# A change to a kernel

A Trainium2 kernel in Tile for eight cores. Each change is traced through the code before it is run; then its result is given, and at the end why.

## The inputs

From the reference program:

~~~python
kernel_name = 'mk_pixart_seq_d1_seqx_r2_222b25'
~~~

The reference program's inputs, by name, type and shape, before any split over the cores:

~~~text
x: bfloat16 [16, 256, 512]
cond_1024: bfloat16 [16, 512]
ctx_1024: bfloat16 [16, 256, 512]
L0_xcond_ln1_w: bfloat16 [1024, 512]
L0_xcond_ln1_b: bfloat16 [1024]
L0_xcond_ln2_w: bfloat16 [1024, 512]
L0_xcond_ln2_b: bfloat16 [1024]
L0_xcond_ln3_w: bfloat16 [1024, 512]
L0_xcond_ln3_b: bfloat16 [1024]
L0_xcond_qkv_w: bfloat16 [1536, 512]
L0_xcond_sa_out_w: bfloat16 [512, 512]
L0_xcond_q_w: bfloat16 [512, 512]
L0_xcond_k_w: bfloat16 [512, 512]
L0_xcond_v_w: bfloat16 [512, 512]
L0_xcond_ca_out_w: bfloat16 [512, 512]
L0_xcond_ffn_w1: bfloat16 [2048, 512]
L0_xcond_ffn_b1: bfloat16 [2048]
L0_xcond_ffn_w2: bfloat16 [512, 2048]
L0_xcond_ffn_b2: bfloat16 [512]
~~~

## The kernel

This version passes the check below.

~~~python
import math
from contextlib import ExitStack
import ml_dtypes
import numpy as np
import concourse.bass as bass
import concourse.tile as tile
from concourse import mybir
from concourse.kernels.custom_comms.operand import get_peer_info
from concourse.libnrt import PhysicalAddress
from concourse.replica_groups import logical_to_physical_core_id
BF = mybir.dt.bfloat16
F32 = mybir.dt.float32
ACT = mybir.ActivationFunctionType
ALU = mybir.AluOpType
AX = mybir.AxisListType
CORES = ("core_a", "core_b", "hbm")
P = "L0_xcond_"
GROUP = [list(range(8))]
D = 512
SCALE = 1.0 / math.sqrt(32)
SLOW = (mybir.EngineType.PE, mybir.EngineType.Activation, mybir.EngineType.DVE)
SWAP = [(i + 16) % 32 for i in range(32)]
def input_shard_spec() -> dict[str, tuple]:
    s = (CORES, None)
    t = (("core_a", "core_b"), "hbm")
    return {
        "x": (CORES, None, None),
        "ctx_1024": (CORES, None, None),
        P + "ln1_w": s,
        P + "ln2_w": s,
        P + "ln3_w": s,
        P + "ln1_b": (CORES,),
        P + "ln2_b": (CORES,),
        P + "ln3_b": (CORES,),
        P + "sa_out_w": t,
        P + "q_w": t,
        P + "k_w": t,
        P + "v_w": t,
        P + "ca_out_w": t,
        P + "ffn_w1": s,
        P + "ffn_w2": t,
    }
def _tables():
    d = np.arange(128) % 32
    inv = 1.0 / 10000.0 ** ((d % 16) / 16.0)
    ang = np.arange(256)[None, :] * inv[:, None]
    sgn = np.where(d < 16, -1.0, 1.0)[:, None]
    sel = np.zeros((128, 4, 128))
    for g in range(4):
        sel[d == g, g, :] = 1.0
    t = np.concatenate([np.eye(128), sel.reshape(128, 512), np.cos(ang), sgn * np.sin(ang)], axis=1)
    return np.ascontiguousarray(t.astype(ml_dtypes.bfloat16))
def chip_core(arm, rank):
    logical = arm.logical - arm.logical % 8 + rank
    return PhysicalAddress.from_phys(logical_to_physical_core_id(logical, arm.node_id_4), node_id=arm.node_id_4)
def weave(*seqs):
    items = []
    for s, seq in enumerate(seqs):
        n = len(seq)
        items += [((i + 0.5) / n, s, i) for i in range(n)]
    for _, s, i in sorted(items):
        seqs[s][i]()
def kernel(tc: tile.TileContext, ins: dict, outs: list) -> None:
    nc = tc.nc
    out = outs[0]
    W = {k[len(P):]: v for k, v in ins.items() if k.startswith(P)}
    x_in, cond, ctx = ins["x"], ins["cond_1024"], ins["ctx_1024"]
    tab_dram = nc.inline_tensor(_tables(), name="tables")
    es = ExitStack()
    with es:
        cp = es.enter_context(tc.tile_pool(name="cp", bufs=1))
        wk = es.enter_context(tc.tile_pool(name="wk", bufs=2))
        psS = es.enter_context(tc.tile_pool(name="psS", bufs=2, space=bass.MemoryType.PSUM))
        psM = es.enter_context(tc.tile_pool(name="psM", bufs=3, space=bass.MemoryType.PSUM))
        psO = es.enter_context(tc.tile_pool(name="psO", bufs=1, space=bass.MemoryType.PSUM))
        ld_es = ExitStack()
        ld = ld_es.enter_context(tc.tile_pool(name="ld", bufs=1))
        tab = cp.tile([128, 640], BF, name="tab")
        cs = cp.tile([128, 512], BF, name="cs")
        ident = tab[:, 0:128]
        cosT, sinT = cs[:, 0:256], cs[:, 256:512]
        e_sb = cp.tile([16, D], BF, name="e_sb")
        lnw = ld.tile([128, 3, D], BF, name="lnw")
        lnb = cp.tile([1, 3, 128], BF, name="lnb")
        xb = cp.tile([128, 4, D], BF, name="xb")
        qkvn = ld.tile([128, 12, D], BF, name="qkvn")
        shn = ld.tile([128, 5, 256], BF, name="shn")
        ctb = ld.tile([128, 4, D], BF, name="ctb")
        w1n = ld.tile([128, 2, D], BF, name="w1n")
        w2n = ld.tile([128, 1024], BF, name="w2n")
        b1n = cp.tile([16, 128], BF, name="b1n")
        b2n = cp.tile([1, D], BF, name="b2n")
        qkv_v = W["qkv_w"].rearrange("(n p) d -> p n d", p=128)
        nc.scalar.preload_act_table_set("natural_log_exp_and_others")
        xv = x_in.rearrange("b (h p) d -> b p h d", p=128)
        nc.sync.dma_start(out=lnw[:, 0, :], in_=W["ln1_w"][:, :])
        nc.scalar.dma_start(out=tab[:, 0:128], in_=tab_dram[:, 0:128])
        nc.sync.dma_start(out=e_sb[:], in_=cond[:, :])
        nc.scalar.dma_start(out=lnb[:, 0, :], in_=W["ln1_b"][None, :])
        nc.sync.dma_start(out=xb[:, 0:2, :], in_=xv[0])
        for i in range(2):
            nc.sync.dma_start(out=qkvn[:, 4 * i:4 * i + 4, :], in_=qkv_v[:, 4 * i:4 * i + 4, :])
        def late_loads(after):
            def load(out, in_):
                d = nc.sync.dma_start(out=out, in_=in_)
                tc.add_manual_dep(d.ins, after.ins.name, mybir.DependencyInfo(
                    mybir.DependencyClass.Sync, mybir.DependencyReason.DATA), reason="exchange first")
            load(xb[:, 2:4, :], xv[1])
            load(qkvn[:, 8:12, :], qkv_v[:, 8:12, :])
            load(cs[:], tab_dram[:, 640:1152])
            for i, n in enumerate(("k_w", "v_w", "sa_out_w", "q_w")):
                load(shn[:, i, :], W[n][:, :])
            for i in (1, 2):
                load(lnw[:, i, :], W[f"ln{i + 1}_w"][:, :])
                load(lnb[:, i, :], W[f"ln{i + 1}_b"][None, :])
            load(ctb[:], ctx.rearrange("b (h p) d -> p (b h) d", p=128))
            load(shn[:, 4, :], W["ca_out_w"][:, :])
            load(w1n[:], W["ffn_w1"].rearrange("(n p) d -> p n d", p=128))
            load(w2n[:], W["ffn_w2"][:, :])
            load(b1n[:], W["ffn_b1"].rearrange("(n p) -> n p", p=128))
            load(b2n[:], W["ffn_b2"][None, :])
            load(tab[:, 128:640], tab_dram[:, 128:640])
        ones = cp.tile([1, 128], BF, name="ones")
        nc.vector.memset(ones[:], 1.0)
        nhalf = cp.tile([128, 2], F32, name="nhalf")
        nc.gpsimd.memset(nhalf[:], -0.5)
        epst = cp.tile([128, 1], F32, name="epst")
        nc.vector.memset(epst[:], 1e-5)
        def evac(eng, out_, in_):
            if eng == "a":
                nc.scalar.copy(out=out_, in_=in_)
            elif eng == "v":
                nc.vector.tensor_copy(out_, in_)
            else:
                nc.any.tensor_copy(out_, in_)
        def gather(dst, src):
            with tc.collective(replica_groups=GROUP, shared_outs=[dst], sems=1) as cc:
                (recv,) = cc.sems
                inc = cc.remote_dma_broadcast_einops(dst, src, remote_sem=recv, repeat="R p f -> S p R f")
                cc.wait_inc(recv, inc, acquire=[dst])
        def to_root(dst, src, stream):
            with tc.collective(replica_groups=GROUP, shared_outs=[dst], sems=1, stream=stream) as cc:
                (recv,) = cc.sems
                for arm in tc.SwitchCoreId([mybir.EngineType.Pool]):
                    rank, root = arm.logical % 8, chip_core(arm, 0)
                    if rank:
                        peer = get_peer_info(arm.pa, root)
                        cc.remote_dma(dst[:, rank - 1, :], src, remote_sem=recv, pid=peer.peer_pid,
                                      routing_id=peer.peer_routing_id, dma_engine_mask=peer.peer_dma_mask)
                    else:
                        cc.wait_entry_barrier(synchronizes=[dst])
                        inc = sum(get_peer_info(chip_core(arm, r), root).peer_dma_mask.bit_count() for r in range(1, 8))
                        cc.wait_inc(recv, inc, acquire=[dst])
        gb = cp.tile([128, 3, 16], F32, name="gb")
        eT = cp.tile([128, 4, 16], BF, name="eT")
        id32 = cp.tile([16, 16], F32, name="id32")
        sent = []
        def cond_T():
            t_ps = psM.tile([128, 4, 16], BF, name="t_ps", tag="m")
            for k in range(4):
                nc.tensor.transpose(t_ps[:, k, :], e_sb[:, k * 128:(k + 1) * 128], ident[0:16, 0:16])
            evac("v", eT[:], t_ps[:])
        def ada_send(lo, n):
            lnT = ld.tile([128, n, 4, 128], BF, name=f"lnT{lo}")
            for i in range(n):
                t_ps = psM.tile([128, 4, 128], BF, name="t_ps", tag="m")
                for k in range(4):
                    nc.tensor.transpose(t_ps[:, k, :], lnw[:, lo + i, k * 128:(k + 1) * 128], ident)
                evac("x", lnT[:, i, :, :], t_ps[:])
            g_ps = psM.tile([16, n, 128], F32, name="g_ps", tag="m")
            for k in range(4):
                nc.tensor.matmul(g_ps[:], eT[:, k, :], lnT[:, :, k, :], start=(k == 0), stop=False)
            nc.tensor.matmul(g_ps[:], ones[:, 0:16], lnb[:, lo:lo + n, :], start=False, stop=True)
            g_own = cp.tile([16, n * 128], F32, name=f"g_own{lo}")
            sent.append(nc.vector.tensor_copy(g_own[:], g_ps[:].rearrange("p a b -> p (a b)")))
            g_all = cp.tile([16, n * 128], F32, name=f"g_all{lo}")
            with tc.collective(replica_groups=GROUP, shared_outs=[g_all[:]], sems=1) as cc:
                (recv,) = cc.sems
                inc = cc.remote_dma_broadcast_einops(
                    g_all[:], g_own[:], remote_sem=recv, rearrange="R (S b) c -> S (R b) c")
                cc.wait_inc(recv, inc, acquire=[g_all[:]])
            return g_all
        def ada_recv(g_all, lo, n):
            gt_ps = psM.tile([128, n, 16], F32, name="gt_ps", tag="m")
            for i in range(n):
                nc.tensor.transpose(gt_ps[:, i, :], g_all[:, i * 128:(i + 1) * 128], id32[:])
            nc.vector.tensor_scalar(out=gb[:, lo:lo + n, 0:8], in0=gt_ps[:, :, 0:8], scalar1=1.0, scalar2=None,
                                    op0=ALU.add)
            nc.vector.tensor_copy(gb[:, lo:lo + n, 8:16], gt_ps[:, :, 8:16])
        qkvT = cp.tile([128, 12, 4, 128], BF, name="qkvT")
        def qkv_T(r):
            t_ps = psS.tile([128, 2, 8, 128], BF, name="t_ps", tag="s")
            for u in range(2):
                for i in range(8):
                    c = 4 * r + 2 * u + i // 4
                    nc.tensor.transpose(t_ps[:, u, i, :], qkvn[:, c, (i % 4) * 128:(i % 4 + 1) * 128], ident)
                evac("va"[u], qkvT[:, 4 * r + 2 * u:4 * r + 2 * u + 2, :, :].rearrange("p a b c -> p (a b) c"),
                     t_ps[:, u, :, :])
        def transposed(dst, src, n, eng):
            t_ps = psM.tile([128, 8, 128], BF, name="t_ps", tag="m")
            for k in range(n):
                nc.tensor.transpose(t_ps[:, k, :], src[:, k * 128:(k + 1) * 128], ident)
            evac(eng, dst, t_ps[:, 0:n, :].rearrange("p a b -> p (a b)"))
        s1 = ld.tile([128, 1024], BF, name="s1")
        s2 = ld.tile([128, 1280], BF, name="s2")
        s3 = ld.tile([128, 1024], BF, name="s3")
        E1 = cp.tile([128, 8, 1024], BF, name="E1")
        E2 = cp.tile([128, 8, 1280], BF, name="E2")
        E3 = cp.tile([128, 8, 1024], BF, name="E3")
        E2w = E2[:, :, 256:1280].rearrange("p r (u k j) -> p r u k j", u=2, k=4)
        b1 = cp.tile([128, 16], F32, name="b1")
        def blk_of(E, c0):
            return lambda t, k: E[:, 2 * t + k // 2, c0 + 128 * (k % 2):c0 + 128 * (k % 2) + 128]
        def rhs_of(E, c0, n=2):
            return lambda k: E[:, k // n::2, c0 + 128 * (k % n):c0 + 128 * (k % n) + 128]
        wk_blk, wv_rhs, wo_rhs, wq_blk = blk_of(E1, 0), rhs_of(E1, 256), rhs_of(E1, 512), blk_of(E1, 768)
        wc_rhs, w2_rhs = rhs_of(E2, 0), rhs_of(E3, 0, 8)
        def layernorm(xs, b, i, box, rs, ne="v", me="vv"):
            def start():
                box["mv"] = wk.tile([128, 2, 2], F32, name="mv")
            def stats(h):
                st = wk.tile([128, 6], F32, name="st")
                nc.vector.bn_stats(st[:], xs(h))
                nc.vector.bn_aggr(box["mv"][:, h, :], st[:])
            def rstd():
                r = box["rstd"] = wk.tile([128, 2], F32, name="rstd")
                v = wk.tile([128, 2], F32, name="v")
                if rs == "a":
                    nc.scalar.activation(v[:], box["mv"][:, :, 1], ACT.Ln, bias=epst[:])
                    nc.scalar.activation(r[:], v[:], ACT.Exp, scale=-0.5)
                else:
                    nc.gpsimd.tensor_scalar(out=v[:], in0=box["mv"][:, :, 1], scalar1=1e-5, scalar2=None, op0=ALU.add)
                    nc.gpsimd.tensor_tensor(out=r[:], in0=v[:], in1=nhalf[:], op=ALU.pow)
                if ne == "a":
                    n = box["nb"] = wk.tile([128, 2], F32, name="nb")
                    nc.vector.scalar_tensor_tensor(out=n[:], in0=box["mv"][:, :, 0], scalar=-1.0, in1=r[:],
                                                   op0=ALU.mult, op1=ALU.mult)
            def norm(h):
                xn = wk.tile([128, D], BF, name="xn")
                if ne == "v":
                    nc.vector.tensor_scalar(out=xn[:], in0=xs(h), scalar1=box["mv"][:, h, 0:1],
                                            scalar2=box["rstd"][:, h:h + 1], op0=ALU.subtract, op1=ALU.mult)
                else:
                    nc.scalar.activation(xn[:], xs(h), ACT.Identity, bias=box["nb"][:, h:h + 1],
                                         scale=box["rstd"][:, h:h + 1])
                if h == 0:
                    box["t"] = psM.tile([128, 4, 256], BF, name="t_ps", tag="m")
                for k in range(4):
                    nc.tensor.transpose(box["t"][:, k, h * 128:(h + 1) * 128], xn[:, k * 128:(k + 1) * 128], ident)
            def mod(k):
                if k == 0:
                    box["xnT"] = wk.tile([128, 4, 256], BF, name="xnT")
                sc = gb[:, i, 2 * k + b:2 * k + b + 1]
                sh = gb[:, i, 8 + 2 * k + b:8 + 2 * k + b + 1]
                if me[k % 2] == "a":
                    nc.scalar.activation(box["xnT"][:, k, :], box["t"][:, k, :], ACT.Identity, bias=sh, scale=sc)
                else:
                    nc.vector.tensor_scalar(out=box["xnT"][:, k, :], in0=box["t"][:, k, :], scalar1=sc, scalar2=sh,
                                            op0=ALU.mult, op1=ALU.add)
            pre = [start] + [lambda h=h: stats(h) for h in range(2)] + [rstd]
            pre += [lambda h=h: norm(h) for h in range(2)]
            return pre, [lambda k=k: mod(k) for k in range(4)]
        def proj_rope(dst, src, blk):
            def part(t2):
                ps = psM.tile([128, 2, 256], F32, name="ps", tag="m")
                for u in range(2):
                    for k in range(4):
                        nc.tensor.matmul(ps[:, u, :], blk(2 * t2 + u, k), src()[:, k, :], start=(k == 0), stop=(k == 3))
                raw = wk.tile([128, 2, 256], BF, name="raw")
                nc.scalar.copy(out=raw[:], in_=ps[:])
                sw = wk.tile([128, 2, 256], BF, name="sw")
                nc.vector.stream_shuffle(sw[:].rearrange("p a b -> p (a b)").bitcast(F32),
                                         raw[:].rearrange("p a b -> p (a b)").bitcast(F32), SWAP)
                ra = wk.tile([128, 2, 256], BF, name="ra")
                nc.vector.tensor_mul(ra[:], raw[:], cosT[:, None, :].to_broadcast([128, 2, 256]))
                nc.vector.tensor_mul(sw[:], sw[:], sinT[:, None, :].to_broadcast([128, 2, 256]))
                nc.vector.tensor_add(dst()[:, 2 * t2:2 * t2 + 2, :], ra[:], sw[:])
            return [lambda t2=t2: part(t2) for t2 in range(2)]
        def proj_v(dst, src, rhs):
            def part(h):
                ps = psM.tile([128, D], F32, name="ps", tag="m")
                for k in range(4):
                    nc.tensor.matmul(ps[:], src()[:, k, h * 128:(h + 1) * 128], rhs(k), start=(k == 0), stop=(k == 3))
                evac("x", dst[:, h, :, 0:32], ps[:].rearrange("p (h d) -> p h d", h=16))
            return [lambda h=h: part(h) for h in range(2)]
        def rows(j):
            return slice(32 * j, 32 * j + 32)
        def att_max(qT, kT, nm, box):
            def part(g):
                s = [psS.tile([128, 2, 512], F32, name="s", tag="s") for _ in range(2)]
                for h in range(2):
                    for j in range(4):
                        nc.tensor.matmul(s[j // 2][:, j % 2, h * 256:(h + 1) * 256],
                                         qT()[rows(j), g, h * 128:(h + 1) * 128], kT()[rows(j), g, :],
                                         start=True, stop=True)
                for jp in range(2):
                    c0 = 64 * jp + g
                    nc.vector.tensor_reduce(
                        out=nm[:, :, c0:c0 + 33:32].rearrange("p h j -> p j h"),
                        in_=s[jp][:].rearrange("p j (h k) -> p j h k", h=2), axis=AX.X, op=ALU.max, negate=True)
            def fin():
                t_ps = psM.tile([128, 256], BF, name="t_ps", tag="m")
                for h in range(2):
                    nc.tensor.transpose(t_ps[:, h * 128:(h + 1) * 128], nm[:, h, :], ident)
                box["nmT"] = wk.tile([128, 256], BF, name="nmT")
                evac("x", box["nmT"][:], t_ps[:])
            return [lambda g=g: part(g) for g in range(4)] + [fin]
        def att_exp(qT, kT, v, box, eng, oT, rzs=None):
            shift = rzs is None
            def scores(g):
                if g == 0:
                    box["o"] = wk.tile([128, 2, D], BF, name="o_sb")
                s = [psS.tile([128, 2, 512], F32, name="s", tag="s") for _ in range(2)]
                for j in range(4 if shift else 0):
                    nc.tensor.matmul(s[j // 2][:, j % 2, :], tab[rows(j), 128 + 128 * g:256 + 128 * g],
                                     box["nmT"][rows(j), None, :].to_broadcast([32, 2, 256]), start=True, stop=False)
                for h in range(2):
                    for j in range(4):
                        nc.tensor.matmul(s[j // 2][:, j % 2, h * 256:(h + 1) * 256],
                                         kT()[rows(j), g, h * 128:(h + 1) * 128], qT()[rows(j), g, :],
                                         start=not shift, stop=not shift or h == 1)
                for jp in range(2):
                    pT = box[g, jp] = wk.tile([128, 2, 2, 256], BF, name="pT", bufs=4)
                    nc.scalar.activation(pT[:].rearrange("p a b c -> p (a b c)"), s[jp][:].rearrange("p a b -> p (a b)"),
                                         ACT.Exp, scale=SCALE)
            def values(g):
                o_ps = psO.tile([128, 2, 4, 33], F32, name="o_ps")
                for j in range(4):
                    for qh in range(2):
                        for h in range(2):
                            nc.tensor.matmul(o_ps[:, qh, j, :], box[g, j // 2][:, j % 2, h, qh * 128:(qh + 1) * 128],
                                             v[:, h, 4 * g + j, :], start=(h == 0), stop=(h == 1))
                rz = rzs[:, g] if rzs is not None else wk.tile([128, 2, 4], F32, name="rz")
                nc.vector.reciprocal(rz[:], o_ps[:, :, :, 32])
                nc.vector.tensor_mul(box["o"][:, :, g * 128:(g + 1) * 128].rearrange("p q (j d) -> p q j d", j=4),
                                     o_ps[:, :, :, 0:32], rz[:].unsqueeze(3).to_broadcast([128, 2, 4, 32]))
            def fin():
                t_ps = psM.tile([128, 4, 256], BF, name="t_ps", tag="m")
                for qh in range(2):
                    for k in range(4):
                        nc.tensor.transpose(t_ps[:, k, qh * 128:(qh + 1) * 128], box["o"][:, qh, k * 128:(k + 1) * 128],
                                            ident)
                evac(eng, oT[:], t_ps[:])
            seq = [lambda: scores(0)]
            for g in range(1, 4):
                seq += [lambda g=g: scores(g), lambda g=g: values(g - 1)]
            return seq + [lambda: values(3), fin]
        def out_proj(dst, oT, rhs, res):
            def part(h):
                ps = psM.tile([128, D], F32, name="ps", tag="m")
                for k in range(4):
                    nc.tensor.matmul(ps[:], oT[:, k, h * 128:(h + 1) * 128], rhs(k), start=(k == 0), stop=(k == 3))
                nc.vector.tensor_add(dst[:, h, :], ps[:], res(h))
            return [lambda h=h: part(h) for h in range(2)]
        def ctx_kv(b, k_dst, v_dst):
            box = {}
            def tr(h):
                if h == 0:
                    box["t"] = psM.tile([128, 4, 256], BF, name="t_ps", tag="m")
                for k in range(4):
                    nc.tensor.transpose(box["t"][:, k, h * 128:(h + 1) * 128], ctb[:, 2 * b + h, k * 128:(k + 1) * 128],
                                        ident)
                if h == 1:
                    box["c"] = wk.tile([128, 4, 256], BF, name="cT")
                    evac("x", box["c"][:], box["t"][:])
            src = lambda: box["c"]
            return ([lambda h=h: tr(h) for h in range(2)] + proj_rope(lambda: k_dst, src, wk_blk)
                    + proj_v(v_dst, src, wv_rhs))
        def ffn1(b, box, direct):
            def start():
                box["h"] = wk.tile([128, 16, 256], BF, name="hT")
            def part(f):
                ps = psM.tile([128, 256], F32, name="ps", tag="m")
                for k in range(4):
                    nc.tensor.matmul(ps[:], E2w[:, f // 2, f % 2, k, :], box["xnT"][:, k, :], start=(k == 0), stop=(k == 3))
                if direct:
                    nc.scalar.activation(box["h"][:, f, :], ps[:], ACT.Gelu, bias=b1[:, f:f + 1])
                else:
                    nc.vector.tensor_scalar(out=box["h"][:, f, :], in0=ps[:], scalar1=b1[:, f:f + 1], scalar2=None,
                                            op0=ALU.add)
            return [start] + [lambda f=f: part(f) for f in range(16)]
        def gelu(box):
            def part(c):
                v = box["h"][:, 4 * c:4 * c + 4, :]
                nc.scalar.activation(v, v, ACT.Gelu)
            return [lambda c=c: part(c) for c in range(4)]
        out_v = out.rearrange("(r b) (h p) d -> b h p r d", b=2, h=2)
        def ffn2(b, box):
            def part(h, q):
                if q == 0:
                    box["f2"] = psM.tile([128, D], F32, name="ps", tag="m")
                for f in range(4 * q, 4 * q + 4):
                    nc.tensor.matmul(box["f2"][:], box["h"][:, f, h * 128:(h + 1) * 128], w2_rhs(f), start=(f == 0),
                                     stop=False)
                if q == 3:
                    nc.tensor.matmul(box["f2"][:], ones[:], b2n[:], start=False, stop=True)
                    y = wk.tile([128, D], BF, name="y")
                    nc.vector.tensor_add(y[:], box["f2"][:], x2[b][:, h, :])
                    ya = yas[(2 * b + h) % 2]
                    nc.sync.dma_start(out=out_v[b, h][:, 0, :], in_=y[:])
                    to_root(ya[:], y[:], f"y{b}{h}")
                    nc.sync.dma_start(out=out_v[b, h][:, 1:8, :], in_=ya[:])
            return [lambda h=h, q=q: part(h, q) for h in range(2) for q in range(4)]
        vS, vC, kS, kC, qS, qC, nm, x1, x2, oTs = ([] for _ in range(10))
        for b in range(2):
            for lst, nme in ((vS, "vS"), (vC, "vC")):
                t = cp.tile([128, 2, 16, 33], BF, name=f"{nme}{b}")
                nc.gpsimd.memset(t[:, :, :, 32:33], 1.0)
                lst.append(t)
            t = cp.tile([128, 2, 128], BF, name=f"nm{b}")
            nc.gpsimd.memset(t[:], 0.0)
            nm.append(t)
            for lst, nme in ((kS, "kS"), (kC, "kC"), (qS, "qS"), (qC, "qC"), (oTs, "oT")):
                lst.append(cp.tile([128, 4, 256], BF, name=f"{nme}{b}"))
            x1.append(cp.tile([128, 2, D], F32, name=f"x1_{b}"))
            x2.append(cp.tile([128, 2, D], F32, name=f"x2_{b}"))
        rzS = cp.tile([128, 2, 4, 2, 4], F32, name="rzS")
        flag = cp.tile([1, 1], mybir.dt.int32, name="flag")
        onec = cp.tile([128, 1], F32, name="onec")
        nc.gpsimd.memset(onec[:], 1.0)
        def check():
            z = rzS[:].rearrange("p b g q j -> p (b g q j)")
            cl = wk.tile([128, 64], F32, name="cl")
            nc.vector.tensor_scalar(out=cl[:], in0=z, scalar1=1e-20, scalar2=1e20, op0=ALU.max, op1=ALU.min)
            nc.vector.tensor_tensor(out=cl[:], in0=cl[:], in1=z, op=ALU.not_equal)
            f_ps = psM.tile([1, 64], F32, name="f_ps", tag="m")
            nc.tensor.matmul(f_ps[:], onec[:], cl[:], start=True, stop=True)
            n = wk.tile([1, 1], F32, name="n")
            nc.vector.tensor_reduce(out=n[:], in_=f_ps[:], axis=AX.X, op=ALU.add)
            nc.vector.tensor_copy(flag[:], n[:])
        def run(seq):
            for t in seq:
                t()
        L = [{} for _ in range(2)]
        S = [{} for _ in range(2)]
        C = [{} for _ in range(2)]
        F = [{} for _ in range(2)]
        def qkv(b):
            src = lambda: L[b]["xnT"]
            return (proj_rope(lambda: qS[b], src, lambda t, k: qkvT[:, t, k, :])
                    + proj_rope(lambda: kS[b], src, lambda t, k: qkvT[:, 4 + t, k, :])
                    + proj_v(vS[b], src, lambda k: qkvT[:, 8:12, k, :]))
        xs1 = lambda b: (lambda h: xb[:, 2 * b + h, :])
        xs2 = lambda b: (lambda h: x1[b][:, h, :])
        xs3 = lambda b: (lambda h: x2[b][:, h, :])
        max_s = lambda b: att_max(lambda: qS[b], lambda: kS[b], nm[b], S[b])
        max_c = lambda b: att_max(lambda: qC[b], lambda: kC[b], nm[b], C[b])
        exp_s = lambda b, z: att_exp(lambda: qS[b], lambda: kS[b], vS[b], S[b], "x", oTs[b], z)
        exp_c = lambda b: att_exp(lambda: qC[b], lambda: kC[b], vC[b], C[b], "x", oTs[b])
        def post1(b, ne="v", me="vv"):
            pre, mod = layernorm(xs2(b), b, 1, L[b], "a", ne, me)
            return (out_proj(x1[b], oTs[b], wo_rhs, xs1(b)) + pre + mod
                    + proj_rope(lambda: qC[b], lambda: L[b]["xnT"], wq_blk))
        op2 = [out_proj(x2[b], oTs[b], wc_rhs, xs2(b)) for b in range(2)]
        ln1 = [layernorm(xs1(b), b, 0, L[b], "a") for b in range(2)]
        ln3 = [layernorm(xs3(0), 0, 2, F[0], "a", "a", "aa"), layernorm(xs3(1), 1, 2, F[1], "p", "v", "vv")]
        cond_T()
        g1 = ada_send(0, 1)
        late_loads(sent[0])
        nc.vector.tensor_copy(id32[:], ident[0:16, 0:16])
        run(ln1[0][0])
        qkv_T(0)
        qkv_T(1)
        ada_recv(g1, 0, 1)
        run(ln1[0][1])
        qkv_T(2)
        transposed(s1[:], shn[:, 0:4, :].rearrange("p a b -> p (a b)"), 8, "x")
        gather(E1[:], s1[:])
        run(qkv(0))
        run(ln1[1][0] + ln1[1][1])
        g2 = ada_send(1, 2)
        def sends():
            def bias1():
                t_ps = psM.tile([128, 16], BF, name="t_ps", tag="m")
                nc.tensor.transpose(t_ps[:], b1n[:], ident[0:16, 0:16])
                nc.vector.tensor_copy(b1[:], t_ps[:])
            return [lambda: transposed(s2[:, 0:256], shn[:, 4, :], 2, "x"),
                    lambda: transposed(s2[:, 256:1280], w1n[:].rearrange("p a b -> p (a b)"), 8, "x"),
                    lambda: gather(E2[:], s2[:]),
                    lambda: transposed(s3[:], w2n[:], 8, "x"),
                    lambda: gather(E3[:], s3[:]), bias1]
        weave(exp_s(0, rzS[:, 0]), qkv(1) + sends())
        ada_recv(g2, 1, 2)
        e1 = exp_s(1, rzS[:, 1])
        weave(e1[:5], post1(0), ctx_kv(0, kC[0], vC[0]))
        weave(e1[5:], max_c(0))
        weave(exp_c(0), post1(1) + [check] + ctx_kv(1, kC[1], vC[1]))
        bad = nc.values_load(flag[0:1, 0:1], engines=SLOW, min_val=0, max_val=8192)
        with tc.If(bad != 0, preferred_fallthrough_block=False):
            for b in range(2):
                run(max_s(b) + exp_s(b, None) + post1(b))
            run(max_c(0) + exp_c(0))
        ld_es.close()
        ff = es.enter_context(tc.tile_pool(name="ff", bufs=2, reuse_waits="tile"))
        yas = [ff.tile([128, 7, D], BF, name=f"ya{i}") for i in range(2)]
        for t in yas:
            nc.gpsimd.memset(t[:], 0.0)
        f2 = ffn2(0, F[0])
        weave(max_c(1), op2[0] + ln3[0][0] + ln3[0][1] + ffn1(0, F[0], True))
        weave(exp_c(1), f2[:4])
        weave(op2[1] + ln3[1][0] + ln3[1][1], f2[4:])
        run(ffn1(1, F[1], True))
        run(ffn2(1, F[1]))
~~~

## The check

Each version is built for the chip and then run in the instruction-level simulator with its race detector on. The run must end, and the outputs must be finite and agree with the reference within bounds. A version can fail by a data race, a semaphore race, a deadlock, NaN or inf, wrong values, a read of memory that it has not written, or a refusal by the build. The simulator fills memory that was never written with NaN and refuses most reads of bytes that still belong to an earlier tile. Tile gives a tile its slot at its first write; tiles of one tag take their slots in the order in which the code first writes them, while other ready work may be reordered; a deadlock over slots is found when the kernel is built.

## Change 1, to the kernel above

~~~diff
--- before.py
+++ after.py
@@ -53,13 +53,17 @@
 def chip_core(arm, rank):
     logical = arm.logical - arm.logical % 8 + rank
     return PhysicalAddress.from_phys(logical_to_physical_core_id(logical, arm.node_id_4), node_id=arm.node_id_4)
-def weave(*seqs):
+def weave(tc, *seqs):
     items = []
-    for s, seq in enumerate(seqs):
-        n = len(seq)
-        items += [((i + 0.5) / n, s, i) for i in range(n)]
-    for _, s, i in sorted(items):
-        seqs[s][i]()
+    for n, entry in enumerate(seqs):
+        seq, lo, hi, pr = (*entry, 0)[:4] if isinstance(entry, tuple) else (entry, 0.0, 1.0, 0)
+        items += [(lo + (hi - lo) * (i + 0.5) / len(seq), n, i, t, pr) for i, t in enumerate(seq)]
+    for *_, t, pr in sorted(items, key=lambda x: x[:3]):
+        if pr:
+            with tc.high_priority(pr):
+                t()
+        else:
+            t()
 def kernel(tc: tile.TileContext, ins: dict, outs: list) -> None:
     nc = tc.nc
     out = outs[0]
@@ -260,14 +264,14 @@
             pre = [start] + [lambda h=h: stats(h) for h in range(2)] + [rstd]
             pre += [lambda h=h: norm(h) for h in range(2)]
             return pre, [lambda k=k: mod(k) for k in range(4)]
-        def proj_rope(dst, src, blk):
+        def proj_rope(dst, src, blk, ev="a"):
             def part(t2):
                 ps = psM.tile([128, 2, 256], F32, name="ps", tag="m")
                 for u in range(2):
                     for k in range(4):
                         nc.tensor.matmul(ps[:, u, :], blk(2 * t2 + u, k), src()[:, k, :], start=(k == 0), stop=(k == 3))
                 raw = wk.tile([128, 2, 256], BF, name="raw")
-                nc.scalar.copy(out=raw[:], in_=ps[:])
+                evac(ev, raw[:], ps[:])
                 sw = wk.tile([128, 2, 256], BF, name="sw")
                 nc.vector.stream_shuffle(sw[:].rearrange("p a b -> p (a b)").bitcast(F32),
                                          raw[:].rearrange("p a b -> p (a b)").bitcast(F32), SWAP)
@@ -285,44 +289,52 @@
             return [lambda h=h: part(h) for h in range(2)]
         def rows(j):
             return slice(32 * j, 32 * j + 32)
-        def att_max(qT, kT, nm, box):
-            def part(g):
-                s = [psS.tile([128, 2, 512], F32, name="s", tag="s") for _ in range(2)]
+        def att_max(qT, kT, nm, box, n=4):
+            def part(g, js):
+                s = {jp: psS.tile([128, 2, 512], F32, name="s", tag="s") for jp in sorted({j // 2 for j in js})}
                 for h in range(2):
-                    for j in range(4):
+                    for j in js:
                         nc.tensor.matmul(s[j // 2][:, j % 2, h * 256:(h + 1) * 256],
                                          qT()[rows(j), g, h * 128:(h + 1) * 128], kT()[rows(j), g, :],
                                          start=True, stop=True)
-                for jp in range(2):
+                for jp, t in s.items():
                     c0 = 64 * jp + g
                     nc.vector.tensor_reduce(
                         out=nm[:, :, c0:c0 + 33:32].rearrange("p h j -> p j h"),
-                        in_=s[jp][:].rearrange("p j (h k) -> p j h k", h=2), axis=AX.X, op=ALU.max, negate=True)
+                        in_=t[:].rearrange("p j (h k) -> p j h k", h=2), axis=AX.X, op=ALU.max, negate=True)
             def fin():
                 t_ps = psM.tile([128, 256], BF, name="t_ps", tag="m")
                 for h in range(2):
                     nc.tensor.transpose(t_ps[:, h * 128:(h + 1) * 128], nm[:, h, :], ident)
                 box["nmT"] = wk.tile([128, 256], BF, name="nmT")
                 evac("x", box["nmT"][:], t_ps[:])
-            return [lambda g=g: part(g) for g in range(4)] + [fin]
-        def att_exp(qT, kT, v, box, eng, oT, rzs=None):
+            def one(g, j):
+                s = psM.tile([128, 2, 256], F32, name="s1", tag="m")
+                for h in range(2):
+                    nc.tensor.matmul(s[:, h, :], qT()[rows(j), g, h * 128:(h + 1) * 128], kT()[rows(j), g, :],
+                                     start=True, stop=True)
+                nc.vector.tensor_reduce(out=nm[:, :, 32 * j + g], in_=s[:], axis=AX.X, op=ALU.max, negate=True)
+            if n == 1:
+                return [lambda g=g, j=j: one(g, j) for g in range(4) for j in range(4)] + [fin]
+            return [lambda g=g, i=i: part(g, range(i, i + n)) for g in range(4) for i in range(0, 4, n)] + [fin]
+        def att_exp(qT, kT, v, box, eng, oT, rzs=None, n=4):
             shift = rzs is None
-            def scores(g):
-                if g == 0:
+            def scores(g, js):
+                if g == 0 and js[0] == 0:
                     box["o"] = wk.tile([128, 2, D], BF, name="o_sb")
-                s = [psS.tile([128, 2, 512], F32, name="s", tag="s") for _ in range(2)]
-                for j in range(4 if shift else 0):
+                s = {jp: psS.tile([128, 2, 512], F32, name="s", tag="s") for jp in sorted({j // 2 for j in js})}
+                for j in js if shift else ():
                     nc.tensor.matmul(s[j // 2][:, j % 2, :], tab[rows(j), 128 + 128 * g:256 + 128 * g],
                                      box["nmT"][rows(j), None, :].to_broadcast([32, 2, 256]), start=True, stop=False)
                 for h in range(2):
-                    for j in range(4):
+                    for j in js:
                         nc.tensor.matmul(s[j // 2][:, j % 2, h * 256:(h + 1) * 256],
                                          kT()[rows(j), g, h * 128:(h + 1) * 128], qT()[rows(j), g, :],
                                          start=not shift, stop=not shift or h == 1)
-                for jp in range(2):
+                for jp, t in s.items():
                     pT = box[g, jp] = wk.tile([128, 2, 2, 256], BF, name="pT", bufs=4)
-                    nc.scalar.activation(pT[:].rearrange("p a b c -> p (a b c)"), s[jp][:].rearrange("p a b -> p (a b)"),
-                                         ACT.Exp, scale=SCALE)
+                    box["last"] = nc.scalar.activation(pT[:].rearrange("p a b c -> p (a b c)"),
+                                                       t[:].rearrange("p a b -> p (a b)"), ACT.Exp, scale=SCALE)
             def values(g):
                 o_ps = psO.tile([128, 2, 4, 33], F32, name="o_ps")
                 for j in range(4):
@@ -341,16 +353,22 @@
                         nc.tensor.transpose(t_ps[:, k, qh * 128:(qh + 1) * 128], box["o"][:, qh, k * 128:(k + 1) * 128],
                                             ident)
                 evac(eng, oT[:], t_ps[:])
-            seq = [lambda: scores(0)]
-            for g in range(1, 4):
-                seq += [lambda g=g: scores(g), lambda g=g: values(g - 1)]
+            seq = []
+            for g in range(4):
+                seq += [lambda g=g, i=i: scores(g, range(i, i + n)) for i in range(0, 4, n)]
+                if g:
+                    seq.append(lambda g=g: values(g - 1))
             return seq + [lambda: values(3), fin]
-        def out_proj(dst, oT, rhs, res):
+        def out_proj(dst, oT, rhs, res, pe=None):
             def part(h):
                 ps = psM.tile([128, D], F32, name="ps", tag="m")
                 for k in range(4):
-                    nc.tensor.matmul(ps[:], oT[:, k, h * 128:(h + 1) * 128], rhs(k), start=(k == 0), stop=(k == 3))
-                nc.vector.tensor_add(dst[:, h, :], ps[:], res(h))
+                    nc.tensor.matmul(ps[:], oT[:, k, h * 128:(h + 1) * 128], rhs(k), start=(k == 0), stop=(k == 3 and pe is None))
+                if pe is not None:
+                    nc.tensor.matmul(ps[:], ident, res(h), start=False, stop=True)
+                    evac(pe, dst[:, h, :], ps[:])
+                else:
+                    nc.vector.tensor_add(dst[:, h, :], ps[:], res(h))
             return [lambda h=h: part(h) for h in range(2)]
         def ctx_kv(b, k_dst, v_dst):
             box = {}
@@ -364,25 +382,28 @@
                     box["c"] = wk.tile([128, 4, 256], BF, name="cT")
                     evac("x", box["c"][:], box["t"][:])
             src = lambda: box["c"]
-            return ([lambda h=h: tr(h) for h in range(2)] + proj_rope(lambda: k_dst, src, wk_blk)
-                    + proj_v(v_dst, src, wv_rhs))
-        def ffn1(b, box, direct):
+            return ([lambda h=h: tr(h) for h in range(2)] + proj_rope(lambda: k_dst, src, wk_blk),
+                    proj_v(v_dst, src, wv_rhs))
+        def ffn1(b, box, how):
             def start():
                 box["h"] = wk.tile([128, 16, 256], BF, name="hT")
             def part(f):
                 ps = psM.tile([128, 256], F32, name="ps", tag="m")
                 for k in range(4):
                     nc.tensor.matmul(ps[:], E2w[:, f // 2, f % 2, k, :], box["xnT"][:, k, :], start=(k == 0), stop=(k == 3))
-                if direct:
-                    nc.scalar.activation(box["h"][:, f, :], ps[:], ACT.Gelu, bias=b1[:, f:f + 1])
-                else:
+                if how[f] == "v":
                     nc.vector.tensor_scalar(out=box["h"][:, f, :], in0=ps[:], scalar1=b1[:, f:f + 1], scalar2=None,
                                             op0=ALU.add)
+                else:
+                    nc.scalar.activation(box["h"][:, f, :], ps[:], ACT.Gelu if how[f] == "g" else ACT.Identity,
+                                         bias=b1[:, f:f + 1])
             return [start] + [lambda f=f: part(f) for f in range(16)]
-        def gelu(box):
+        def gelu(box, after):
             def part(c):
                 v = box["h"][:, 4 * c:4 * c + 4, :]
-                nc.scalar.activation(v, v, ACT.Gelu)
+                i = nc.scalar.activation(v, v, ACT.Gelu)
+                tc.add_manual_dep(i.ins, after["last"].ins.name, mybir.DependencyInfo(
+                    mybir.DependencyClass.NoSync, mybir.DependencyReason.DATA), reason="exp table in use")
             return [lambda c=c: part(c) for c in range(4)]
         out_v = out.rearrange("(r b) (h p) d -> b h p r d", b=2, h=2)
         def ffn2(b, box):
@@ -396,10 +417,10 @@
                     nc.tensor.matmul(box["f2"][:], ones[:], b2n[:], start=False, stop=True)
                     y = wk.tile([128, D], BF, name="y")
                     nc.vector.tensor_add(y[:], box["f2"][:], x2[b][:, h, :])
-                    ya = yas[(2 * b + h) % 2]
+                    ya = E1[:, 0:7, 512 * h:512 * h + 512]
                     nc.sync.dma_start(out=out_v[b, h][:, 0, :], in_=y[:])
-                    to_root(ya[:], y[:], f"y{b}{h}")
-                    nc.sync.dma_start(out=out_v[b, h][:, 1:8, :], in_=ya[:])
+                    to_root(ya, y[:], f"y{b}{h}")
+                    nc.sync.dma_start(out=out_v[b, h][:, 1:8, :], in_=ya)
             return [lambda h=h, q=q: part(h, q) for h in range(2) for q in range(4)]
         vS, vC, kS, kC, qS, qC, nm, x1, x2, oTs = ([] for _ in range(10))
         for b in range(2):
@@ -444,17 +465,36 @@
         xs2 = lambda b: (lambda h: x1[b][:, h, :])
         xs3 = lambda b: (lambda h: x2[b][:, h, :])
         max_s = lambda b: att_max(lambda: qS[b], lambda: kS[b], nm[b], S[b])
-        max_c = lambda b: att_max(lambda: qC[b], lambda: kC[b], nm[b], C[b])
-        exp_s = lambda b, z: att_exp(lambda: qS[b], lambda: kS[b], vS[b], S[b], "x", oTs[b], z)
+        max_c = lambda b, n=4: att_max(lambda: qC[b], lambda: kC[b], nm[b], C[b], n)
+        exp_s = lambda b, z, n=4: att_exp(lambda: qS[b], lambda: kS[b], vS[b], S[b], "x", oTs[b], z, n)
         exp_c = lambda b: att_exp(lambda: qC[b], lambda: kC[b], vC[b], C[b], "x", oTs[b])
-        def post1(b, ne="v", me="vv"):
-            pre, mod = layernorm(xs2(b), b, 1, L[b], "a", ne, me)
-            return (out_proj(x1[b], oTs[b], wo_rhs, xs1(b)) + pre + mod
-                    + proj_rope(lambda: qC[b], lambda: L[b]["xnT"], wq_blk))
+        def post1(b, rs="a", pe="a", ev="a", ne="v", me="vv"):
+            pre, mod = layernorm(xs2(b), b, 1, L[b], rs, ne, me)
+            return (out_proj(x1[b], oTs[b], wo_rhs, xs1(b), pe) + pre + mod
+                    + proj_rope(lambda: qC[b], lambda: L[b]["xnT"], wq_blk, ev))
         op2 = [out_proj(x2[b], oTs[b], wc_rhs, xs2(b)) for b in range(2)]
         ln1 = [layernorm(xs1(b), b, 0, L[b], "a") for b in range(2)]
-        ln3 = [layernorm(xs3(0), 0, 2, F[0], "a", "a", "aa"), layernorm(xs3(1), 1, 2, F[1], "p", "v", "vv")]
+        ln3 = [layernorm(xs3(0), 0, 2, F[0], "p", "v", "vv"), layernorm(xs3(1), 1, 2, F[1], "p", "v", "vv")]
         cond_T()
+        mbp = psS.tile([128, 512], F32, name="mbp", tag="s")
+        nc.vector.memset(mbp[:], 2.0)
+        mbs = cp.tile([128, 512], F32, name="mbs")
+        mbe = cp.tile([128, 512], F32, name="mbe")
+        mbo = cp.tile([128, 512], BF, name="mbo")
+        nc.vector.memset(mbs[:], 1.0)
+        nc.vector.memset(mbe[:], 1.0)
+        nc.gpsimd.tensor_tensor(out=mbs[:, 0:256], in0=mbe[:, 0:256], in1=mbe[:, 0:256], op=ALU.pow)
+        nc.gpsimd.tensor_tensor(out=mbs[:, 0:256], in0=mbe[:, 0:256], in1=mbe[:, 0:1].to_broadcast([128, 256]), op=ALU.pow)
+        nc.gpsimd.tensor_mul(mbo[:, 0:256], mbe[:, 0:256], mbs[:, 0:256])
+        nc.scalar.activation(mbs[:, 0:256], mbp[:, 0:256], ACT.Ln)
+        nc.scalar.activation(mbs[:], mbp[:], ACT.Ln)
+        nc.scalar.activation(mbs[:], mbs[:], ACT.Exp, scale=-1.0)
+        nc.scalar.activation(mbs[:, 0:256], mbs[:, 0:256], ACT.Exp, scale=-1.0)
+        nc.vector.reciprocal(mbs[:, 0:256], mbp[:, 0:256])
+        nc.vector.tensor_mul(mbo[:, 0:256], mbp[:, 0:256], mbs[:, 0:256])
+        nc.vector.tensor_mul(mbo[:], mbp[:], mbs[:])
+        nc.vector.tensor_reduce(out=mbs[:, 0:1], in_=mbo[:], axis=AX.X, op=ALU.max)
+        nc.vector.tensor_max(mbo[:, 0:256], mbo[:, 0:256], mbo[:, 256:512])
         g1 = ada_send(0, 1)
         late_loads(sent[0])
         nc.vector.tensor_copy(id32[:], ident[0:16, 0:16])
@@ -479,25 +519,28 @@
                     lambda: gather(E2[:], s2[:]),
                     lambda: transposed(s3[:], w2n[:], 8, "x"),
                     lambda: gather(E3[:], s3[:]), bias1]
-        weave(exp_s(0, rzS[:, 0]), qkv(1) + sends())
+        weave(tc, exp_s(0, rzS[:, 0]), qkv(1) + sends())
         ada_recv(g2, 1, 2)
-        e1 = exp_s(1, rzS[:, 1])
-        weave(e1[:5], post1(0), ctx_kv(0, kC[0], vC[0]))
-        weave(e1[5:], max_c(0))
-        weave(exp_c(0), post1(1) + [check] + ctx_kv(1, kC[1], vC[1]))
+        ck0, cv0 = ctx_kv(0, kC[0], vC[0])
+        ck1, cv1 = ctx_kv(1, kC[1], vC[1])
+        weave(tc, exp_s(1, rzS[:, 1]), (post1(0, "p", "v", "a"), 0.0, 0.9), ck0 + cv0)
+        m0 = max_c(0, 2)
+        tc.mark_branch_hint_location("checked", hint="LikelyTaken", engines=SLOW)
+        weave(tc, m0[:-1], (post1(1, "a", "a", "a", "a", "aa"), 0.0, 0.8), ck1 + cv1, ([check], 0.0, 0.1, 300))
         bad = nc.values_load(flag[0:1, 0:1], engines=SLOW, min_val=0, max_val=8192)
-        with tc.If(bad != 0, preferred_fallthrough_block=False):
+        with tc.If(bad != 0, preferred_fallthrough_block=True, label="checked"):
             for b in range(2):
                 run(max_s(b) + exp_s(b, None) + post1(b))
-            run(max_c(0) + exp_c(0))
+            run(max_c(0)[:-1])
         ld_es.close()
-        ff = es.enter_context(tc.tile_pool(name="ff", bufs=2, reuse_waits="tile"))
-        yas = [ff.tile([128, 7, D], BF, name=f"ya{i}") for i in range(2)]
-        for t in yas:
-            nc.gpsimd.memset(t[:], 0.0)
+        run(m0[-1:])
+        m1 = max_c(1, 1)
+        weave(tc, exp_c(0), m1[:-1])
+        run(m1[-1:])
+        f1 = ffn1(0, F[0], 16 * "v")
         f2 = ffn2(0, F[0])
-        weave(max_c(1), op2[0] + ln3[0][0] + ln3[0][1] + ffn1(0, F[0], True))
-        weave(exp_c(1), f2[:4])
-        weave(op2[1] + ln3[1][0] + ln3[1][1], f2[4:])
-        run(ffn1(1, F[1], True))
+        weave(tc, exp_c(1), op2[0] + ln3[0][0] + ln3[0][1] + f1)
+        g = gelu(F[0], C[1])
+        weave(tc, (op2[1] + ln3[1][0] + ln3[1][1], 0.0, 0.8, 150), (g, 0.0, 0.4), (f2, 0.3, 1.0))
+        run(ffn1(1, F[1], 16 * "g"))
         run(ffn2(1, F[1]))
~~~

### Trace

1. The hunks in order.
- `weave(tc, ...)`: entries may be tuples with a window and a priority.
- `proj_rope`: `raw` is evacuated through `evac(ev, ...)`.
- `att_max`: width `n`, plus `one(g, j)` with a one-bank tile `s1` in tag "m".
- `att_exp`: `scores(g, js)` and `box["last"]`.
- `out_proj`: optional `pe`, an identity matmul adding the residual in PSUM.
- `ctx_kv` returns a pair; `ffn1` takes a string; `gelu` takes a dependency.
- `ffn2`: `ya` becomes a slice of `E1`; pool `ff` and its memsets go.
- New block: `mbp` (tag "s"), and `mbs`, `mbe`, `mbo` in `cp`, with instructions on four engines.
- The schedule: `If` label and hint, `exp_c(0)` moved behind the `If`, `m0`, `m1`, and a deferred gelu.

2. `weave`. A plain list becomes `(entry, 0.0, 1.0, 0)`. A triple becomes (seq, lo, hi, 0) through `(*entry, 0)[:4]`, and a quadruple keeps its own priority. The sort key is `x[:3]`, so lambdas are never compared. All callers pass `tc`. This closes.

3. `att_max` tiling. With n=2, `range(0, 2)` gives one tile for jp=0, and j=0 and j=1 use halves `[:, 0, :]` and `[:, 1, :]`. Each half is 512 fp32, a whole 2 KiB bank. Do two row tiles write one bank? The Trainium skill's PSUM page says that raises a collision. Here each j has its own bank, and the two h writes of one j share a row tile. With n=1, `s1` is 2*256*4 = 2048 bytes, one bank for one j. The column is `32 * j + g`; in `part`, `64 * jp + g` with step 32 gives the same columns (j=3, g=2: 98 both ways). Output `nm[:, :, c]` is [128, 2] and the reduced input is [128, 2]. Closed.

4. `scores(g, js)` with n=4 reproduces the old loops: `range(0, 4)` yields jp 0 and 1, and `js[0] == 0` allocates `o_sb` at g=0. Closed.

5. `out_proj` with pe="a". Four matmuls have start only at k=0, then `nc.tensor.matmul(ps[:], ident, res(h), start=False, stop=True)`. In `post1`, `res` is `xb`, bf16 like `ident`, so ident.T @ xb is the residual. `op2` uses x1, which is F32, but leaves `pe` None and keeps the vector add. No mixed-dtype matmul arises.

6. The repair branch. The `If` overwrites `nm[0]` and `nm[1]` by `max_s`. After it `m0[-1]` transposes `nm[0]`. Is that stale? `run(max_c(0)[:-1])` rewrites all 16 columns of `nm[0]` inside the branch, and `m1` rewrites `nm[1]` afterwards. Unused columns keep the memset zero. `exp_c(0)` then reads `C[0]["nmT"]`, written by `run(m0[-1:])`. `check` reads `rzS`, filled by both `exp_s` runs written before it, and `flag` is loaded after it. Closed.

7. Gelu order. `gelu` sits at 0.05, 0.15, 0.25, 0.35; `f2` at 0.34, 0.43, ... . Part q of h=0 reads `h[4q..4q+3]`. q=0 comes after c0, and q=3 at 0.61 comes after c3. `after["last"]` is `C[1]["last"]`, set in the previous weave. The edge has the same direction as the one in `late_loads`. ScalarE both produces it and runs the gelu, so NoSync suffices. Closed.

8. `psM` slots: three. In the last weave f2 is held from 0.34 to 0.61, and again from 0.69. The ln3 `t` tile is held from norm(0) at 0.43 to mod(3) at 0.77. Two are held at most, so one stays free. In the weave with `post1(1)`, `t`, the ctx `t` and one short tile make three, with no fourth held. No cycle appears.

9. `ya` in E1. `E1[:, 0:7, 512 * h:512 * h + 512]` is [128, 7, 512]; `dst[:, rank - 1, :]` covers 0..6. Who still reads E1? The weights `wk`, `wv`, `wo`, `wq` are last read in the ctx and `post1` steps and in the `If`, all written before `ffn2`. On the root, `dst` is in the collective's `shared_outs`, so senders likely wait for those reads. The b=1 use of a half follows the output DMA of b=0, an access to the same bytes. On the other ranks the bytes are gathered weights, finite and written, so the store does not read unwritten memory. Closed.

10. The `mb` block for legality. GpSimd touches only `mbe`, `mbs`, `mbo` in SBUF, never `mbp`. `nc.vector.memset(mbp[:], 2.0)` is a 4-byte write to PSUM. `tensor_mul(mbo, mbp, mbs)` has one PSUM input. `mbs[:, 256:512]` is written by memset, then Ln and Exp. Values stay near 0.5, so no NaN. `mbp` takes 2 KiB of a 4 KiB "s" slot, and PSUM stays at 4 + 3 + 1 banks.

11. Space, in bytes per partition, since `cp` grows by 2048 + 2048 + 1024 = 5120 in a nearly full SBUF.
- `cp` before: tab, cs, e_sb, lnb 4096; xb 4096; b1n, b2n, ones 1536; small constants, gb, eT, id32 about 450; g_own and g_all 3072; qkvT 12288; E1, E2, E3 53248; b1 64; vS and vC 4*2112 = 8448; nm 1024; ten k, q and oT tiles 20480; x1 and x2 16384; rzS, flag, onec about 320. Sum about 125500.
- `wk`, two slots each: xn 2048, xnT 4096, raw, sw, ra 6144, nmT 1024, o_sb 4096, pT 4*2048 = 8192, cT 4096, hT 16384, y 2048, small ones about 960. Sum about 49090.
- `ld`: lnw 3072, qkvn 12288, shn 2560, ctb 4096, w1n 2048, w2n 2048, lnT0 and lnT1 3072, s1, s2, s3 6656. Sum 35840.

12. Before: about 210430. The Trainium skill's SBUF page gives 224 KiB less 16 KiB of descriptor scratch, about 208 KiB, which is 212992. The passing kernel leaves about 2560. After: about 215550, over by about 2560.

13. Does anything offset it? The removed `ff` held 4*7168 = 28672, but was opened after `ld_es.close()`, inside the 35840 that `ld` gave back. It was never part of the peak. `cp`, `wk` and `ld` are open together, and `mbs`, `mbe`, `mbo` have their own names in a bufs=1 pool. No tag of `wk` or `ld` goes away: `nmT` and `cT` are still used. The growth stands uncompensated. What remains uncertain is the exact carve-out, which that page gives only as approximate.

14. Weighing. Scheduling, tiling, the branch and the reuse of E1 all closed. The one fault is certain on every schedule if the limit is 208 KiB: three pools open at once need about 210.5 KiB. It is met first, while the kernel is built. The forecast is a refusal for lack of SBUF, with a pass left if the usable size is larger than stated.

Verdict before the run: the build refuses it (chance of passing: 39 in 100).

### Result

The version was refused by the build.

~~~text
ValueError: Not enough space for pool "ld" with 35 kb per partition, max_allocated=0 in MemoryType.SB. There was 32.34375 kb per partition left
Pool allocated at kernel.py:98
~~~

## Why change 1 failed

Another version passed the same check. Against the failing version:

~~~diff
--- before.py
+++ after.py
@@ -478,23 +478,22 @@
         cond_T()
         mbp = psS.tile([128, 512], F32, name="mbp", tag="s")
         nc.vector.memset(mbp[:], 2.0)
-        mbs = cp.tile([128, 512], F32, name="mbs")
-        mbe = cp.tile([128, 512], F32, name="mbe")
-        mbo = cp.tile([128, 512], BF, name="mbo")
-        nc.vector.memset(mbs[:], 1.0)
+        mbs = x1[0].rearrange("p a b -> p (a b)")
+        mbe = cp.tile([128, 256], F32, name="mbe")
+        mbo = oTs[0].rearrange("p a b -> p (a b)")
+        nc.vector.memset(mbs[:, 0:512], 1.0)
         nc.vector.memset(mbe[:], 1.0)
         nc.gpsimd.tensor_tensor(out=mbs[:, 0:256], in0=mbe[:, 0:256], in1=mbe[:, 0:256], op=ALU.pow)
         nc.gpsimd.tensor_tensor(out=mbs[:, 0:256], in0=mbe[:, 0:256], in1=mbe[:, 0:1].to_broadcast([128, 256]), op=ALU.pow)
         nc.gpsimd.tensor_mul(mbo[:, 0:256], mbe[:, 0:256], mbs[:, 0:256])
         nc.scalar.activation(mbs[:, 0:256], mbp[:, 0:256], ACT.Ln)
-        nc.scalar.activation(mbs[:], mbp[:], ACT.Ln)
-        nc.scalar.activation(mbs[:], mbs[:], ACT.Exp, scale=-1.0)
+        nc.scalar.activation(mbs[:, 0:512], mbp[:], ACT.Ln)
+        nc.scalar.activation(mbs[:, 0:512], mbs[:, 0:512], ACT.Exp, scale=-1.0)
         nc.scalar.activation(mbs[:, 0:256], mbs[:, 0:256], ACT.Exp, scale=-1.0)
         nc.vector.reciprocal(mbs[:, 0:256], mbp[:, 0:256])
         nc.vector.tensor_mul(mbo[:, 0:256], mbp[:, 0:256], mbs[:, 0:256])
-        nc.vector.tensor_mul(mbo[:], mbp[:], mbs[:])
-        nc.vector.tensor_reduce(out=mbs[:, 0:1], in_=mbo[:], axis=AX.X, op=ALU.max)
-        nc.vector.tensor_max(mbo[:, 0:256], mbo[:, 0:256], mbo[:, 256:512])
+        nc.vector.tensor_mul(mbo[:, 0:512], mbp[:], mbs[:, 0:512])
+        nc.vector.tensor_reduce(out=mbs[:, 0:1], in_=mbo[:, 0:512], axis=AX.X, op=ALU.max)
         g1 = ada_send(0, 1)
         late_loads(sent[0])
         nc.vector.tensor_copy(id32[:], ident[0:16, 0:16])
~~~

The build runs out of SBUF. The block after `cond_T()` adds three tiles to pool `cp`, which has `bufs=1` and gives each name its own bytes: `mbs` and `mbe`, [128, 512] F32, 2048 bytes each, and `mbo`, [128, 512] BF, 1024 bytes. That is 5120 bytes, 5 KiB per partition. Pools `cp`, `wk` and `ld` are open together until `ld_es.close()`.

The message says pool "ld" needs 35 kb and 32.34375 kb are left, a shortfall of 2.65625 kb (2720 bytes). Without the 5 KiB, 37.34375 kb would be left, so the earlier kernel fitted with 2.34375 kb (2400 bytes) over. The removed `ff` pool gives nothing back here: it was opened only after `ld` closed.

The rule, that pools open together must fit one partition, is the message's; the skill's SBUF page gives about 208 KiB usable on trn2.

The repair cures it. `mbs = x1[0].rearrange(...)` and `mbo = oTs[0].rearrange(...)` borrow tiles already allocated, and `mbe` shrinks to [128, 256] F32, 1024 bytes. Growth falls to 1 KiB, inside the 2.34375 kb. Dropping `tensor_max` saves no space.

On a chip. The build refuses this version, so no program exists and nothing reaches a chip.

The trace in hindsight. The forecast was right, by the right cause. Steps 11 to 13 decided it: 5120 bytes of growth in `cp`, with `ff` offsetting nothing. The 35840 bytes for `ld` equal the message's 35 kb. The trace's overshoot of "about 2560" is really 2720 bytes, and its spare "about 2560" before the change is 2400; both were marked approximate. Step 1 is false in one detail: the new block has instructions on three engines (`nc.vector`, `nc.gpsimd`, `nc.scalar`), not four. Step 8 overcounts in the weave with `post1(1)`: the ctx `t` is evacuated at 0.25, before `norm(0)` first writes the other `t` at about 0.37, so the two are not held together. Neither slip touches the verdict. The doubt about the exact carve-out, left open in steps 13 and 14, is settled by the message. The passing version keeps the lines closed in steps 2 to 9, and its pass bears those out in the simulator only on the paths that ran. Step 8's count of psM slots was argued from written order, and the pass shows no deadlock there.

To carry over. When a change adds named tiles to a `bufs=1` pool, add up in bytes every pool open at the same time, and credit a removed pool only if it was open at that peak.
